# A change to a kernel

A Trainium2 kernel in raw Bass. Each change is traced through the code before it is run; then its result is given, and at the end why.

## The inputs

From the reference program:

~~~python
kernel_name = 'mk_prb_d1_jaxref_r4_b26716'
_drawn_inputs = setup_inputs
def setup_inputs(seed: int=0):
    np.random.seed(seed)
    _w = jnp.asarray
    def _L0_attn_setup():
        import jax, jax.numpy as jnp
        import numpy as np
        import math
        D_MODEL = 512
        NUM_HEADS = 16
        HEAD_DIM = D_MODEL // NUM_HEADS
        key = jax.random.key(seed)
        k_x, k_wqkv, k_bqkv, k_wo, k_bo = jax.random.split(key, 5)
        B, S = (2, 512)
        scale = 1.0 / math.sqrt(D_MODEL)
        return {'x': jax.random.normal(k_x, (B, S, D_MODEL), dtype=jnp.float32), 'w_qkv': jax.random.normal(k_wqkv, (3 * D_MODEL, D_MODEL), dtype=jnp.float32) * scale, 'b_qkv': jax.random.normal(k_bqkv, (3 * D_MODEL,), dtype=jnp.float32) * 0.01, 'w_out': jax.random.normal(k_wo, (D_MODEL, D_MODEL), dtype=jnp.float32) * scale, 'b_out': jax.random.normal(k_bo, (D_MODEL,), dtype=jnp.float32) * 0.01}
    _L0_attn_in = _L0_attn_setup()
    def _L0_ffn_setup():
        import jax, jax.numpy as jnp
        import numpy as np
        HIDDEN = 512
        INTER = 1408
        B, S = (2, 512)
        def _ternary(key, shape):
            return jax.random.randint(key, shape, -1, 2).astype(jnp.float32)
        key = jax.random.key(seed)
        ks = jax.random.split(key, 7)
        x = jax.random.normal(ks[0], (B, S, HIDDEN), dtype=jnp.float32)
        gate_w = _ternary(ks[1], (INTER, HIDDEN))
        up_w = _ternary(ks[2], (INTER, HIDDEN))
        down_w = _ternary(ks[3], (HIDDEN, INTER))
        gate_s = jax.random.uniform(ks[4], (INTER,), minval=0.01, maxval=0.1, dtype=jnp.float32)
        up_s = jax.random.uniform(ks[5], (INTER,), minval=0.01, maxval=0.1, dtype=jnp.float32)
        down_s = jax.random.uniform(ks[6], (HIDDEN,), minval=0.01, maxval=0.1, dtype=jnp.float32)
        return {'x': x, 'gate_w': gate_w, 'up_w': up_w, 'down_w': down_w, 'gate_s': gate_s, 'up_s': up_s, 'down_s': down_s}
    _L0_ffn_in = _L0_ffn_setup()
    _d = {'L0_attn_x': _L0_attn_in['x'], 'L0_attn_w_qkv': _L0_attn_in['w_qkv'], 'L0_attn_b_qkv': _L0_attn_in['b_qkv'], 'L0_attn_w_out': _L0_attn_in['w_out'], 'L0_attn_b_out': _L0_attn_in['b_out'], 'L0_ffn_gate_w': _L0_ffn_in['gate_w'], 'L0_ffn_up_w': _L0_ffn_in['up_w'], 'L0_ffn_down_w': _L0_ffn_in['down_w'], 'L0_ffn_gate_s': _L0_ffn_in['gate_s'], 'L0_ffn_up_s': _L0_ffn_in['up_s'], 'L0_ffn_down_s': _L0_ffn_in['down_s']}
    _x0 = _d['L0_attn_x']
    _d['L0_attn_x'] = jax.random.normal(jax.random.fold_in(jax.random.key(seed), 1), (16, 512, 512), dtype=_x0.dtype)
    del _x0
    return _d
def setup_inputs(seed=0):
    import zlib
    import numpy as np
    out = dict(_drawn_inputs(seed))
    spreads = {}
    factors = {'L0_attn_b_qkv': 8.0, 'L0_attn_b_out': 8.0}
    for name, (base, spread) in spreads.items():
        noise = np.random.default_rng([zlib.crc32(name.encode()), seed]).standard_normal(out[name].shape)
        drawn = base * np.exp(spread * noise) if base else spread * noise
        out[name] = jnp.asarray(drawn.astype(out[name].dtype))
    for name, factor in factors.items():
        out[name] = (out[name] * factor).astype(out[name].dtype)
    return out
~~~

## The kernel

This version passes the check below. Parts that the changes do not touch are left out, as marked.

~~~python
from contextlib import ExitStack
import concourse.bass as bass
from concourse import mybir
ACT = mybir.ActivationFunctionType
ALU = mybir.AluOpType
AX = mybir.AxisListType
F32 = mybir.dt.float32
F16 = mybir.dt.float16
I32 = mybir.dt.int32
D = 512
S = 512
NG = 4
HPG = 4
INTER = 1408
NI = INTER // 128
EPS = 1e-5
XS = 2.0 ** 11
WS = 2.0 ** 16
QS = 2.0 ** 7
PS = 2.0 ** 15
HS = 2.0 ** 4
MASK = -1.0e30
# ... lines 23 to 28 stand in the diff
    def __init__(self, nc, ctx):
        self.nc, self.ctx = nc, ctx
        self.kinds = {}
        self.items = {}
        self.sems, self.count = {}, {}
        self.token, self.done = {}, {}
        self.clock = {}
        self.bank_free = [(0.0, i, None) for i in range(6)]
        self.dma_clock = 0.0
    def sem(self, name):
        if name not in self.sems:
            self.sems[name] = self.ctx.enter_context(self.nc.semaphore(name))
            self.count[name] = 0
        return self.sems[name]
    def task(self, engine, kind, due, cost, makes, waits, issues, sem=None, takes=None, frees=None, bytes_=0):
        self.kinds.setdefault(engine, {}).setdefault(kind, []).append(
            (due, cost, makes, [w for w in waits if w is not None], issues, sem, takes, frees, bytes_))
    def start(self, engine, t):
        waits, takes = t[3], t[6]
        at = self.clock.get(engine, 0.0)
        for w in waits:
            if w not in self.done:
                return None
            at = max(at, self.done[w])
        if takes is not None:
            if not self.bank_free:
                return None
            at = max(at, min(self.bank_free)[0])
        return at
    def arrange(self):
# ... lines 59 to 61 left out
        while True:
            pick = None
            for e, kinds in self.kinds.items():
                at_engine = self.clock.get(e, 0.0)
                choice = None
                for k, n in heads[e].items():
# ... lines 68 to 70 left out
                    at = self.start(e, t)
# ... lines 72 to 80 left out
            _, at, e, k, (due, cost, makes, waits, issues, sem, takes, frees, bytes_) = pick
            heads[e][k] += 1
            tokens = [self.token[w] for w in waits]
            bank = None
            if takes is not None:
                free = min(self.bank_free)
                self.bank_free.remove(free)
                bank = bank_of[takes] = free[1]
                if free[2] is not None:
                    tokens.append(free[2])
            elif frees is not None:
                bank = bank_of[frees[0]]
            name = sem or "s_" + e
            by = 16 if bytes_ else 1
            self.sem(name)
            for i, issue in enumerate(issues):
                final = i == len(issues) - 1
                self.items.setdefault(e, []).append((tokens if i == 0 else [], issue, bank, name if final else None, by, (k, makes)))
            self.count[name] += by
            self.token[makes] = (name, self.count[name])
            self.clock[e] = at + cost
            end = at + cost + self.LAT
            if bytes_:
                self.dma_clock = max(self.dma_clock, at + 1.2) + bytes_
                end = self.dma_clock + 0.9
            self.done[makes] = end
            if frees is not None and frees[1]:
                self.bank_free.append((end, bank, self.token[makes]))
# ... lines 109 to 111 left out
    def play(self, engine, eng):
        reached = {}
        for tokens, issue, bank, sem, by, _ in self.items[engine]:
            need = {}
            for s, n in tokens:
                if n > reached.get(s, 0):
                    need[s] = max(need.get(s, 0), n)
            for s, n in need.items():
                eng.wait_ge(self.sems[s], n)
                reached[s] = n
            ins = issue(eng) if bank is None else issue(eng, bank)
            if sem is not None:
# ... lines 124 to 131 stand in the diff
        return [(2 * p + k, 3, 0)]
    if k < 4:
        return [(2 * p + k - 2, 2, 0), (2 * p + k - 2, 0, 384)]
    return [(2 * p, 1, 0), (2 * p + 1, 1, 256)]
def fast_path(nc, ctx, B, x, w_qkv, b_qkv, w_out, b_out, gate, up, down, gate_s, up_s, down_s, out):
    sb = lambda name, shape, dt: ctx.enter_context(nc.sbuf_tensor(name, shape, dt))
    plan = Plan(nc, ctx)
    DEBUG.append(plan)
    wqkv = sb("wqkv", [128, 2, 12, 4, 128], F16)
    wout = sb("wout", [128, 2, 4, 512], F16)
    wg = sb("wg", [128, NI, 4, 128], F16)
    wu = sb("wu", [128, NI, 4, 128], F16)
    wd = sb("wd", [128, NI, 512], F16)
    mask = sb("mask", [128, 512], F32)
    bout = sb("bout", [128, 512], F32)
    dsc = sb("dsc", [128, 512], F32)
    bq = sb("bq", [128, 12], F32)
    gus = sb("gus", [128, 2, NI], F32)
    gsh = sb("gsh", [128, NI], F32)
    cis = sb("cis", [128, NI], F32)
    half = sb("half", [128, 1], F32)
    xnT = [sb(f"xnT{i}", [128, 8, 512], F16) for i in range(2)]
    vv = sb("vv", [128, 2, 4, 512], F16)
    q32 = [sb(f"q32_{i}", [128, 512], F32) for i in range(2)]
# ... lines 156 to 164 stand in the diff
    fh = [sb(f"fh{i}", [128, 256], F32) for i in range(3)]
    ht = [sb(f"ht{i}", [128, 2, 256], F16) for i in range(4)]
    att = sb("att", [128, 2, 4, 512], F16)
    res = [sb(f"res{i}", [128, 512], F32) for i in range(4)]
    dtmp = sb("dtmp", [128, 512], F32)
    xin = [sb(f"xin{i}", [128, 512], F32) for i in range(2)]
    xs32 = sb("xs32", [128, 512], F32)
    xhl = [sb(f"xhl{i}", [128, 2, 512], F16) for i in range(2)]
    lst = [sb(f"lst{i}", [128, 12], F32) for i in range(2)]
    bank = [ctx.enter_context(nc.psum_tensor(f"bank{i}", [128, 512], F32)) for i in range(8)]
    dbank = bank[6:8]
    scratch = nc.dram_tensor("stack", [2, 4, 96, 2, 512], F16, kind="Internal").ap()
    def before(kind, n, *more):
        return (kind, n, *more) if n >= 0 else None
    def matmul_issues(products):
        return [lambda e, i, f=f, s=s, p=p, t=t: e.matmul(*f(i), start=s, stop=p, skip_group_check=True,
                                                          **({} if t is None else {"tile_position": t}))
                for f, s, p, t in products]
    MM = {512: 0.2135, 384: 0.160, 256: 0.107, 128: 0.0535}
    plan.task("pool", "setup", -99, 0.5, "mask0", [], [lambda e: e.memset(mask[:, :], 0.0)])
# ... lines 185 to 190 stand in the diff
                                    (bout[:, :], b_out.to_broadcast([128, 512])))):
        plan.task("sp", "small", -20, 0.6, ("small", n), [], [lambda e, dst=dst, src=src: e.dma_start(dst, src)],
                  sem=f"s_small{n}", bytes_=0.3)
    plan.task("pool", "setup", -99, 0.1, "bq", [("small", 0)], [lambda e: e.tensor_scalar(
        bq[:, :], bq[:, :], QS, 1.0, op0=ALU.mult, op1=ALU.mult)])
    plan.task("pool", "setup", -99, 0.1, "gsh", [("small", 1)], [lambda e: e.tensor_scalar(
        gsh[:, :], gus[:, 0], 0.5 / XS, 1.0, op0=ALU.mult, op1=ALU.mult)])
    plan.task("pool", "setup", -99, 0.1, "cis0", [("small", 1), ("small", 2)], [lambda e: e.tensor_tensor(
        cis[:, :], gus[:, 0], gus[:, 1], ALU.mult)])
    plan.task("pool", "setup", -99, 0.1, "cis", ["cis0"], [lambda e: e.tensor_scalar(
        cis[:, :], cis[:, :], 0.5 * HS / (XS * XS), 1.0, op0=ALU.mult, op1=ALU.mult)])
    plan.task("pool", "setup", -99, 0.5, "dsc", [("small", 3)], [lambda e: e.tensor_scalar(
        dsc[:, :], dsc[:, :], 1.0 / HS, 1.0, op0=ALU.mult, op1=ALU.mult)])
    slots = [xnT[1][:, 2 * i:2 * i + 2, :].rearrange("p a b -> p (a b)").bitcast(F32) for i in range(4)]
    slots += [res[i][:, :] for i in range(4)]
    chunks = []
    def stage(src, due):
        n = len(chunks)
        s = n % NST
        plan.task("sp", "weight", due - 2, 0.6, ("chunk", n), [chunks[n - NST] if n >= NST else None],
                  [lambda e: e.dma_start(slots[s], src)], sem=f"s_w{s}", bytes_=0.73)
        return n, slots[s]
    def load_split(key, src, hi, lo, due):
        n, sl = stage(src, due)
        chunks.append(key)
        plan.task("act", "weight", due, 0.52, ("hi", key), [("chunk", n)],
                  [lambda e: e.activation(hi, sl, ACT.Copy, scale=WS)])
        plan.task("dve", "weight", due, 0.6, key, [("hi", key)],
                  [lambda e: e.scalar_tensor_tensor(lo, sl, WS, hi, ALU.mult, ALU.subtract)])
    def load_plain(key, src, dst, due):
        n, sl = stage(src, due)
        chunks.append(key)
        if n % 2:
            plan.task("act", "weight", due, 0.52, key, [("chunk", n)], [lambda e: e.activation(dst, sl, ACT.Copy)])
        else:
            plan.task("dve", "weight", due, 0.34, key, [("chunk", n)], [lambda e: e.tensor_copy(dst, sl)])
    for k, m in enumerate((0, 4, 8, 9)):
        load_split(("wqkv", m), w_qkv[m], wqkv[:, 0, m].rearrange("p a b -> p (a b)"),
                   wqkv[:, 1, m].rearrange("p a b -> p (a b)"), -12 + k)
    def load_ffn(i, due):
        load_plain(("wg", i), gate[i], wg[:, i].rearrange("p a b -> p (a b)"), due)
        load_plain(("wu", i), up[i], wu[:, i].rearrange("p a b -> p (a b)"), due)
        load_plain(("wd", i), down[i], wd[:, i], due)
    order = [("f", 0), ("f", 1), 1, 5, ("f", 2), ("f", 3), 10, 11, ("f", 4), ("f", 5), 2, 6, ("f", 6), ("f", 7), 3, 7,
             ("f", 8), ("f", 9), ("f", 10)]
    for k, m in enumerate(order):
        due = -7 + 1.0 * k
        if isinstance(m, tuple):
            load_ffn(m[1], due)
        else:
            load_split(("wqkv", m), w_qkv[m], wqkv[:, 0, m].rearrange("p a b -> p (a b)"),
                       wqkv[:, 1, m].rearrange("p a b -> p (a b)"), due)
# ... lines 243 to 254 stand in the diff
            st[:, 8:9], st[:, 7:8], EPS, 1.0 / (XS * XS), op0=ALU.add, op1=ALU.mult)])
        plan.task("pool", "norm", d, 0.47, ("rs", n), [("var", n), "half"], [lambda e: e.tensor_tensor(
            st[:, 9:10], st[:, 8:9], half[:, :], ALU.pow)])
        plan.task("dve", "norm", d, 0.46, ("xs", n), [("rs", n), before("xl", n - 1)], [lambda e: e.tensor_scalar(
            xs32[:, :], xi[:, :], st[:, 6:7], st[:, 9:10], op0=ALU.subtract, op1=ALU.mult)])
        plan.task("pool", "norm", d, 0.59, ("xh", n), [("xs", n), before("xT", n - 2)], [lambda e: e.tensor_scalar(
            hl[:, 0], xs32[:, :], 1.0, 1.0, op0=ALU.mult, op1=ALU.mult)])
        plan.task("dve", "norm", d, 0.6, ("xl", n), [("xh", n)], [lambda e: e.tensor_tensor(
            hl[:, 1], xs32[:, :], hl[:, 0], ALU.subtract)])
        free = [("gu", b - 2, 2 * NI - 1), ("v", b - 2, 1, 1), ("qk", 4 * (b - 2) + 3, 1)] if b >= 2 else []
        if b == 1:
            free = last_in_slot[:4]
        dst = xnT[b % 2][:, :, 128 * t:128 * t + 128]
        plan.task("sp", "xT", d + 1, 0.6, ("xT", n), [("xl", n)] + free, [lambda e: e.dma_start_transpose(
            dst, hl[:, :, :].rearrange("p a b -> p (a b)"))], sem=f"s_xT{n % 2}", bytes_=0.9)
    def xn_ready(b):
        return [("xT", 4 * b + 2), ("xT", 4 * b + 3)]
    def qk(G, c):
        b, g = divmod(G, 4)
        m = g + 4 * c
        d = 10 * G - 7 + c
        xt = xnT[b % 2]
        prods = [(lambda i, wp=wp, xp=xp, kt=kt: (bank[i][:, :], wqkv[:, wp, m, kt], xt[:, 4 * xp + kt]),
                  kt == 0 and not wp and not xp, kt == 3 and wp == 1, None)
                 for kt in range(4) for wp, xp in ((0, 0), (0, 1), (1, 0))]
        plan.task("pe", "qk", d, 12 * MM[512], ("qk", G, c), [("wqkv", m)] + xn_ready(b), matmul_issues(prods),
                  takes=("qk", G, c))
        s = wide(("qk", G, c))
        plan.task("act", "wide", d + 1, 0.58, ("q32", G, c), [("qk", G, c), "bq", s[1]], [lambda e, i: e.activation(
            s[0][:, :], bank[i][:, :], ACT.Identity, bias=bq[:, m:m + 1], scale=QS / (XS * WS))],
            frees=(("qk", G, c), True))
        kp = qkp[G % 2]
        hi, lo = ((1, 0), (2, 3))[c]
        w = [before("sst", G - 2, k) for k in range(3)] if c == 0 else []
        plan.task("pool", "wide", d + 1.2, 0.59, ("qh", G, c), [("q32", G, c)] + w, [lambda e: e.tensor_scalar(
            kp[:, hi], s[0][:, :], 1.0, 1.0, op0=ALU.mult, op1=ALU.mult)])
        plan.task("pool", "wide", d + 1.2, 1.11, ("ql", G, c), [("qh", G, c)], [lambda e: e.tensor_tensor(
            kp[:, lo], s[0][:, :], kp[:, hi], ALU.subtract)])
        q32_free.append(("ql", G, c))
    q32_users, q32_free = [], []
    def wide(name):
        n = len(q32_users)
        q32_users.append(name)
        return q32[n % 2], q32_free[n - 2] if n >= 2 else None
    def stack(G):
        kp = qkp[G % 2]
        d = 10 * G - 4
        for blk, (a, step) in enumerate(((1, 1), (1, 2), (0, 2))):
            src = kp[:, a:a + step + 1:step, :]
            plan.task("sp", "stack", d, 0.6, ("sst", G, blk), [("ql", G, 0), ("ql", G, 1), before("stk", G - 2)],
                      [lambda e, src=src, blk=blk: e.dma_start(scratch[G % 2, :, 32 * blk:32 * blk + 32], src)],
                      sem=f"s_sst{blk}", bytes_=0.73)
        plan.task("sp", "stack", d, 0.6, ("stk", G), [("sst", G, blk) for blk in range(3)] + [before("s", U * (G - 1) - 1)],
                  [lambda e: e.dma_start(stk[G % 2][:, :, :, :], scratch[G % 2].rearrange("j r c t -> r j c t"))],
                  sem=f"s_stk{G % 2}", bytes_=2.2)
    def v(b, hf, tp):
        d = 40 * b + (-3 if hf == 0 else 6) + tp
        xt = xnT[b % 2]
        prods = [(lambda i, wp=wp, xp=xp, kt=kt, tl=tl: (
            bank[i][:, 256 * tl:256 * tl + 256], xt[:, 4 * xp + kt, 128 * (2 * tp + tl):128 * (2 * tp + tl) + 128],
            wqkv[:, wp, 8 + 2 * hf:10 + 2 * hf, kt]), kt == 0 and not wp and not xp, kt == 3 and xp == 1, None)
            for tl in range(2) for kt in range(4) for wp, xp in ((0, 0), (1, 0), (0, 1))]
        plan.task("pe", "v", d, 24 * MM[256], ("v", b, hf, tp), [("wqkv", 8 + 2 * hf), ("wqkv", 9 + 2 * hf)] + xn_ready(b),
                  matmul_issues(prods), takes=("v", b, hf, tp))
        psum = lambda i: bank[i][:, :].rearrange("p (a f) -> p a f", a=2)
        hi = vv[:, 0, 2 * tp:2 * tp + 2, 256 * hf:256 * hf + 256]
        lo = vv[:, 1, 2 * tp:2 * tp + 2, 256 * hf:256 * hf + 256]
        c = QS / (XS * WS)
        plan.task("act", "v", d + 1, 0.5, ("vh", b, hf, tp), [("v", b, hf, tp), before("av", 4 * (b - 1) + 2 * hf + 1)],
                  [lambda e, i: e.activation(hi, psum(i), ACT.Copy, scale=c)], frees=(("v", b, hf, tp), False))
        plan.task("dve", "v", d + 1.2, 0.6, ("vl", b, hf, tp), [("vh", b, hf, tp)], [lambda e, i: e.scalar_tensor_tensor(
            lo, psum(i), c, hi, ALU.mult, ALU.subtract)], frees=(("v", b, hf, tp), True))
    def unit(n):
# ... lines 328 to 334 stand in the diff
            for j, qt, off, w, c in tiles]
        plan.task("pe", "s", n, sum(MM[t[3]] for t in tiles), ("s", n), [("stk", G)], matmul_issues(prods), takes=("s", n))
        plan.task("dve", "max", n + 0.2, 1.042 * W / 1e3 + 0.075 * len(tiles), ("max", n),
                  [("s", n), "mask", before("hi", n - NP32), before("lo", n - NP32)],
                  [lambda e, i, off=off, w=w, c=c: e.tensor_tensor_reduce(
# ... lines 340 to 350 stand in the diff
            st_r[:, c0:c0 + nt], st_r[:, c0:c0 + nt], PS, None, op0=ALU.mult)])
        plan.task("act", "hi", n + 0.8, 0.833 * W / 1e3 + 0.19 * len(tiles), ("hi", n),
                  [("rec", n)] + [before("pt", 2 * G + j // 2 - 1, qt) for j, qt, off, w, c in tiles],
                  [lambda e, j=j, qt=qt, off=off, w=w, c=c: e.activation(
                      phl[qt][:, j % 2, 0], pb[:, off:off + w], ACT.Copy, scale=st_r[:, c:c + 1])
                   for j, qt, off, w, c in tiles])
        plan.task("dve", "lo", n + 1.2, 1.042 * W / 1e3 + 0.065 * len(tiles), ("lo", n), [("hi", n)],
                  [lambda e, j=j, qt=qt, off=off, w=w, c=c: e.scalar_tensor_tensor(
                      phl[qt][:, j % 2, 1], pb[:, off:off + w], st_r[:, c:c + 1], phl[qt][:, j % 2, 0],
                      ALU.mult, ALU.subtract) for j, qt, off, w, c in tiles])
        p, k = divmod(u, 5)
        for qt in {1: (3,), 3: (2, 0), 4: (1,)}.get(k, ()):
            nb = 4 * (qt + 1)
            plan.task("sp", "trans", n + 2, 0.6, ("pt", 2 * G + p, qt), [("lo", n), before("lo", n - 1), before("av", G - 1)],
                      [lambda e, qt=qt, nb=nb: e.dma_start_transpose(
                          pt[p][:, 12 * qt:12 * qt + nb, :], phl[qt][:, :, :, :].rearrange("p a b c -> p (a b c)"))],
                      sem=f"s_pt{qt}", bytes_=0.112 * nb)
    def av(G):
        b, g = divmod(G, 4)
        d = 10 * G + 13
        def moving(j, part, kt):
            jj = j % 2
            step = 12 + 2 * jj + part
            a = step * kt + 2 * jj + part + kt
            return pt[j // 2][:, a:a + step * (3 - kt) + 1:step, :]
        prods = [(lambda i, kt=kt, vp=vp, pp=pp, j=j: (
            bank[i][32 * j:32 * j + 32, 128 * kt:512], vv[:, vp, kt, 128 * g + 32 * j:128 * g + 32 * j + 32],
            moving(j, pp, kt)), kt == 0 and k == 0, kt == 3 and k == 2, (0, 32 * j))
            for kt in range(4) for k, (vp, pp) in enumerate(((0, 0), (1, 0), (0, 1))) for j in range(4)]
        plan.task("pe", "av", d, 2.35, ("av", G), [("pt", 2 * G + p, qt) for p in range(2) for qt in range(4)] + [
            ("vl", b, g // 2, 0), ("vl", b, g // 2, 1)], matmul_issues(prods), takes=("av", G))
        s = wide(("av", G))
        plan.task("act", "wide", d + 1, 0.58, ("a32", G), [("av", G), "bq", s[1]], [lambda e, i: e.activation(
            s[0][:, :], bank[i][:, :], ACT.Identity, bias=bq[:, 8 + g:9 + g], scale=1.0 / PS)], frees=(("av", G), True))
# ... lines 385 to 389 left out
    def residual(b, t):
        d = 40 * b + (18, 19, 34, 35)[t]
        w = [("y", b - 1, t)] if b else [last_in_slot[4 + t]]
        plan.task("sp", "res", d, 0.6, ("xr", b, t), w, [lambda e: e.dma_start(
            res[t][:, :], x[b, 128 * t:128 * t + 128, :])], sem=f"s_res{t}", bytes_=0.73)
        plan.task("pool", "res", d + 1, 1.22, ("res", b, t), [("xr", b, t), ("small", 4)], [lambda e: e.tensor_tensor(
            res[t][:, :], res[t][:, :], bout[:, :], ALU.add)])
    def o(b, t):
# ... lines 398 to 406 left out
        plan.task("sp", "y", d + 2, 0.6, ("y", b, t), [("oy", b, t)], [lambda e: e.dma_start(
            out[b, 128 * t:128 * t + 128, :], res[t][:, :])], sem=f"s_y{t}", bytes_=0.73)
    def ffn(b, c):
        hf, k = divmod(c, NI)
        f = 2 * NI * b + c
        d = 40 * b + 5 + 1.8 * c
        xt = xnT[b % 2]
        tt, hh, hs = ft[f % 3], fh[f % 3], ht[f % 4]
        prods = [(lambda i, z=z, w=w, kt=kt, xp=xp: (
            bank[i][:, 256 * z:256 * z + 256], w[:, k, kt], xt[:, 4 * xp + kt, 256 * hf:256 * hf + 256]),
            kt == 0 and xp == 0, kt == 3 and xp == 1, None)
            for z, w in enumerate((wg, wu)) for kt in range(4) for xp in range(2)]
        plan.task("pe", "gu", d, 16 * MM[256], ("gu", b, c), [("wg", k), ("wu", k)] + xn_ready(b), matmul_issues(prods),
                  takes=("gu", b, c))
        plan.task("act", "ffn", d + 0.8, 0.37, ("ft", f), [("gu", b, c), "gsh", before("fh", f - 3)], [lambda e, i: e.activation(
            tt[:, :], bank[i][:, 0:256], ACT.Tanh, scale=gsh[:, k:k + 1])], frees=(("gu", b, c), False))
        plan.task("dve", "ffn", d + 1, 0.34, ("fa", f), [("ft", f)], [lambda e, i: e.scalar_tensor_tensor(
            tt[:, :], tt[:, :], 1.0, bank[i][:, 0:256], ALU.add, ALU.mult)], frees=(("gu", b, c), False))
        plan.task("dve", "ffn", d + 1, 0.34, ("fh", f), [("fa", f), "cis", before("fl", f - 3)], [lambda e, i: e.scalar_tensor_tensor(
            hh[:, :], bank[i][:, 256:512], cis[:, k:k + 1], tt[:, :], ALU.mult, ALU.mult)], frees=(("gu", b, c), True))
        plan.task("pool", "ffn", d + 1.3, 0.37, ("fhh", f), [("fh", f), before("d", f - 4)], [lambda e: e.tensor_scalar(
            hs[:, 0], hh[:, :], 1.0, 1.0, op0=ALU.mult, op1=ALU.mult)])
        plan.task("pool", "ffn", d + 1.3, 0.63, ("fl", f), [("fhh", f)], [lambda e: e.tensor_tensor(
            hs[:, 1], hh[:, :], hs[:, 0], ALU.subtract)])
        prods = [(lambda i, tl=tl, pp=pp: (dbank[tl][:, :], hs[:, pp, 128 * tl:128 * tl + 128], wd[:, k]),
                  k == 0 and pp == 0, k == NI - 1 and pp == 1, None) for tl in range(2) for pp in range(2)]
        w = [before("dd", 2 * b + hf - 1, tl) for tl in range(2)] if k == 0 else []
        plan.task("pe", "dn", d + 3, 4 * MM[512], ("d", f), [("fl", f), ("wd", k)] + w,
                  [lambda e, g=g: g(e, 0) for g in matmul_issues(prods)])
        if k == NI - 1:
            for tl in range(2):
                t = 2 * hf + tl
                plan.task("dve", "dn", d + 4, 0.6, ("dd", 2 * b + hf, tl), [("d", f), "dsc"] + (
                    [("dy", *divmod(4 * b + t - 1, 4))] if 4 * b + t else []), [lambda e, tl=tl: e.tensor_tensor(
                        dtmp[:, :], dbank[tl][:, :], dsc[:, :], ALU.mult)])
                plan.task("pool", "dn", d + 4, 1.22, ("dy", b, t), [("dd", 2 * b + hf, tl), ("res", b, t)], [lambda e, t=t: e.tensor_tensor(
# ... lines 443 to 452 stand in the diff
            av(G - 1)
        stack(G)
    av(4 * B - 1)
    for b in range(B):
        for hf in range(2):
            for tp in range(2):
                v(b, hf, tp)
        for t in range(4):
            residual(b, t)
# ... lines 462 to 467 stand in the diff
        def _(eng):
            plan.play("pe", eng)
        @block.vector
        def _(eng):
            plan.play("dve", eng)
        @block.scalar
        def _(eng):
            plan.play("act", eng)
        @block.gpsimd
        def _(eng):
            plan.play("pool", eng)
        @block.sync
        def _(eng):
            plan.play("sp", eng)
# ... lines 482 to 487 stand in the diff
    import numpy as _np
    import concourse.bacc as _bacc
    from concourse import mybir as _mybir
    from concourse.bass_utils import run_bass_kernel_spmd as _run
    a = {n: _np.asarray(inputs[n]) for n in _INS}
    tiles = lambda w: w.reshape(w.shape[0] // 128, 128, 4, 128).transpose(0, 3, 2, 1).reshape(-1, 128, 512)
    cols = lambda s: s.reshape(-1, 128).T
    laid = {
        "x": a["L0_attn_x"],
        "w_qkv": tiles(a["L0_attn_w_qkv"]),
        "b_qkv": cols(a["L0_attn_b_qkv"]),
        "w_out": a["L0_attn_w_out"].T.reshape(4, 128, 512),
        "b_out": a["L0_attn_b_out"].reshape(1, 512),
        "gate": tiles(a["L0_ffn_gate_w"]),
        "up": tiles(a["L0_ffn_up_w"]),
        "down": a["L0_ffn_down_w"].T.reshape(11, 128, 512),
        "gate_s": cols(a["L0_ffn_gate_s"]),
        "up_s": cols(a["L0_ffn_up_s"]),
        "down_s": a["L0_ffn_down_s"].reshape(1, 512),
    }
    nc = _bacc.Bacc("TRN2", target_bir_lowering=False, num_devices=1)
    arrays, args = {}, []
    for name, v in laid.items():
        v = _np.ascontiguousarray(v)
        arrays[f"in_{name}_dram"] = v
        args.append(nc.dram_tensor(f"in_{name}_dram", v.shape, _mybir.dt.from_np(v.dtype), kind="ExternalInput").ap())
    args.append(nc.dram_tensor("out_0_dram", a["L0_attn_x"].shape, _mybir.dt.from_np(_np.dtype("float32")), kind="ExternalOutput").ap())
    fused_block(nc, *args)
    r = _run(nc, [arrays], core_ids=[0])
    return r.results[0]["out_0_dram"]
~~~

## The check

Each version is built for the chip and then run in the instruction-level simulator with its race detector on. The run must end, and the outputs must be finite and agree with the reference within bounds. A version can fail by a data race, a semaphore race, a deadlock, NaN or inf, wrong values, a read of memory that it has not written, or a refusal by the build. The simulator fills memory that was never written with NaN and refuses most reads of bytes that still belong to an earlier tile. The race detector takes semaphore waits and drains, with what follows from them, as order. Queue order serves between TensorE's matmuls and transposes, except in the row-tile case below; on another engine it does not order a compute instruction's write after an earlier compute instruction's read, whatever the distance. It also counts as data races, when nothing orders them, two engines on one PSUM bank and 32-partition quadrant, reads included; two matmuls from different row tiles of one tiling mode into one bank and quadrant; and two Pool instructions in which different Q7 cores both read or both write the same 16 partitions, the cores being counted from each operand's start partition. A wait on an engine's compute instruction covers its earlier compute instructions. Most reads of SBUF or PSUM bytes last written under another tensor's name are refused, padding included.

## Change 1, to the kernel above

~~~diff
--- before.py
+++ after.py
@@ -23,6 +23,7 @@
 U = 10
 NP32 = 5
 NST = 8
+NSTAT = 8
 DEBUG = []
 class Plan:
     LAT = 0.08
@@ -124,8 +125,13 @@
                 ins.then_inc(self.sems[sem], by)
 def fused_block(nc, x, w_qkv, b_qkv, w_out, b_out, gate, up, down, gate_s, up_s, down_s, out):
     B = x.shape[0]
+    args = (B, x, w_qkv, b_qkv, w_out, b_out, gate, up, down, gate_s, up_s, down_s, out)
     with ExitStack() as ctx:
-        fast_path(nc, ctx, B, x, w_qkv, b_qkv, w_out, b_out, gate, up, down, gate_s, up_s, down_s, out)
+        flag = fast_path(nc, ctx, *args)
+        general = nc.values_load(flag[0:1, 0:1], min_val=0, max_val=3)
+    with nc.If(general > 0), ExitStack() as ctx:
+        general_path(nc, ctx, *args)
+    nc.end_ifs()
 def segs(u):
     p, k = divmod(u, 5)
     if k < 2:
@@ -156,9 +162,15 @@
     qkp = [sb(f"qkp{i}", [128, 4, 512], F16) for i in range(2)]
     stk = [sb(f"stk{i}", [96, 4, 2, 512], F16) for i in range(2)]
     p32 = [sb(f"p32_{i}", [128, 512], F32) for i in range(NP32)]
-    st_m = sb("st_m", [128, 2 * 16], F32)
-    st_s = sb("st_s", [128, 2 * 16], F32)
-    st_r = sb("st_r", [128, 2 * 16], F32)
+    st_m = sb("st_m", [128, 2 * NSTAT], F32)
+    st_s = sb("st_s", [128, 2 * NSTAT], F32)
+    st_r = sb("st_r", [128, 2 * NSTAT], F32)
+    miss = sb("miss", [128, 3 * NI], F16)
+    large = sb("large", [128, 3 * NI], F16)
+    most = sb("most", [128, 20], F32)
+    ones = sb("ones", [128, 1], F32)
+    flag = sb("flag", [1, 4], F32)
+    flag_i = sb("flag_i", [1, 1], I32)
     phl = [sb(f"phl{i}", [128, 2, 2, 128 * (i + 1)], F16) for i in range(4)]
     pt = [sb(f"pt{i}", [128, 52, 128], F16) for i in range(2)]
     ft = [sb(f"ft{i}", [128, 256], F32) for i in range(3)]
@@ -185,6 +197,7 @@
     plan.task("pool", "setup", -99, 0.3, "mask", ["mask0"], [lambda e: e.affine_select(
         out=mask[:, 384:512], in_=mask[:, 384:512], compare_op=ALU.is_ge, fill=MASK, base=0,
         pattern=[[-1, 128]], channel_multiplier=1)])
+    plan.task("pool", "setup", -99, 0.1, "ones", [], [lambda e: e.memset(ones[:, :], 1.0)])
     plan.task("pool", "setup", -99, 0.1, "half", [], [lambda e: e.memset(half[:, :], -0.5)])
     for n, (dst, src) in enumerate(((bq[:, :], b_qkv), (gus[:, 0], gate_s), (gus[:, 1], up_s),
                                     (dsc[:, :], down_s.to_broadcast([128, 512])),
@@ -243,12 +256,56 @@
     for k in range(4):
         load_split(("wout", k), w_out[k], wout[:, 0, k], wout[:, 1, k], 14 + k)
     last_in_slot = [max((n, c) for n, c in enumerate(chunks) if n % NST == s)[1] for s in range(NST)]
+    def check_plain(n, d):
+        src, w16 = [(gate, wg), (up, wu), (down, wd)][n // NI][0][n % NI], (wg, wu, wd)[n // NI][:, n % NI]
+        if n < 2 * NI:
+            w16 = w16.rearrange("p a b -> p (a b)")
+        sl, xi, free = xin_take(("check", n))
+        key = (("wg", "wu", "wd")[n // NI], n % NI)
+        plan.task("sp", "xin", d - 3, 0.6, ("again", n), [free], [lambda e: e.dma_start(xi[:, :], src)],
+                  sem=f"s_xin{sl}", bytes_=0.73)
+        plan.task("dve", "check", d, 0.67, ("check", n), [("again", n), key], [lambda e: e.scalar_tensor_tensor(
+            xi[:, :], xi[:, :], 1.0, w16, ALU.mult, ALU.not_equal, accum_out=miss[:, n:n + 1])])
+        plan.task("dve", "check", d, 0.6, ("large", n), [], [lambda e: e.tensor_reduce(
+            large[:, n:n + 1], w16, AX.X, ALU.max, apply_absolute_value=True)])
+    def check_most(n, key, src, d):
+        plan.task("dve", "check", d, 0.6, ("most", n), [key], [lambda e: e.tensor_reduce(
+            most[:, n:n + 1], src, AX.X, ALU.max, apply_absolute_value=True)])
+    def check_end(d):
+        col = lambda a, b=None: most[:, a:(b or a + 1)]
+        def op(name, cost, waits, issue):
+            plan.task("dve", "check", d, cost, name, waits, [issue])
+        op("c_v", 0.1, [("most", n) for n in range(19)] + [("xs", 4 * B - 2)], lambda e: e.tensor_reduce(flag_p[:, 1:2], col(8, 12), AX.X, ALU.max))
+        op("c_o", 0.1, ["c_v"], lambda e: e.tensor_reduce(flag_p[:, 2:3], col(12, 16), AX.X, ALU.max))
+        op("c_vo", 0.1, ["c_v", "c_o"], lambda e: e.tensor_scalar(flag_p[:, 1:3], flag_p[:, 1:3], WS / 1024, None, op0=ALU.is_ge))
+        op("c_w", 0.1, ["c_vo"], lambda e: e.tensor_scalar(col(0, 16), col(0, 16), WS / 2, None, op0=ALU.is_gt))
+        op("c_b", 0.1, ["c_w"], lambda e: e.tensor_scalar(col(16), col(16), 128 * QS, None, op0=ALU.is_gt))
+        op("c_h", 0.1, ["c_b"], lambda e: e.tensor_scalar(col(17), col(17), 0.5 * 65504 / (XS * XS * D * D), None, op0=ALU.is_gt))
+        op("c_d", 0.1, ["c_h"], lambda e: e.tensor_scalar(col(18), col(18), 1.0 / HS, None, op0=ALU.is_gt))
+        op("c_m", 0.1, ["c_d"], lambda e: e.tensor_reduce(col(19), col(0, 19), AX.X, ALU.add))
+        op("c_l", 0.1, [("large", n) for n in range(3 * NI)], lambda e: e.tensor_scalar(large[:, :], large[:, :], 1.0, None, op0=ALU.is_gt))
+        op("c_e", 0.1, ["c_l"] + [("check", n) for n in range(3 * NI)], lambda e: e.tensor_tensor(miss[:, :], miss[:, :], large[:, :], ALU.add))
+        op("c_n", 0.1, ["c_e"], lambda e: e.tensor_reduce(flag_p[:, 0:1], miss[:, :], AX.X, ALU.add))
+        op("c_s", 0.1, ["c_m", "c_n"], lambda e: e.tensor_tensor(flag_p[:, 0:1], flag_p[:, 0:1], col(19), ALU.add))
+        plan.task("pe", "check", d, 0.1, "c_p", ["c_s", "ones"], [lambda e, i: e.matmul(
+            bank[i][0:1, 0:3], ones[:, :], flag_p[:, 0:3], start=True, stop=True)], takes="c_p")
+        plan.task("dve", "check", d, 0.1, "c_f", ["c_p"], [
+            lambda e, i: e.tensor_scalar(flag[:, 0:1], bank[i][0:1, 0:1], 0.5, None, op0=ALU.is_gt),
+            lambda e, i: e.tensor_scalar(flag[:, 1:3], bank[i][0:1, 1:3], 0.5, None, op0=ALU.is_lt)], frees=("c_p", True))
+        op("c_g", 0.1, ["c_f"], lambda e: e.tensor_reduce(flag[:, 3:4], flag[:, 0:3], AX.X, ALU.add))
+        op("c_i", 0.1, ["c_g"], lambda e: e.tensor_copy(flag_i[:, :], flag[:, 3:4]))
+    flag_p = lst[0]
+    xin_users = []
+    def xin_take(name):
+        n = len(xin_users)
+        xin_users.append(name)
+        return n % 2, xin[n % 2], xin_users[n - 2] if n >= 2 else None
     def norm(b, t):
         n = 4 * b + t
         d = 40 * b - 24 + 3 * t if b else -20 + t
-        xi, st, hl = xin[n % 2], lst[n % 2], xhl[n % 2]
-        plan.task("sp", "xin", d - 3, 0.6, ("xin", n), [before("xs", n - 2)],
-                  [lambda e: e.dma_start(xi[:, :], x[b, 128 * t:128 * t + 128, :])], sem=f"s_xin{n % 2}", bytes_=0.73)
+        (sl, xi, free), st, hl = xin_take(("xs", n)), lst[n % 2], xhl[n % 2]
+        plan.task("sp", "xin", d - 3, 0.6, ("xin", n), [free],
+                  [lambda e: e.dma_start(xi[:, :], x[b, 128 * t:128 * t + 128, :])], sem=f"s_xin{sl}", bytes_=0.73)
         plan.task("dve", "norm", d, 0.6, ("bn", n), [("xin", n)], [lambda e: e.bn_stats(st[:, 0:6], xi[:, :])])
         plan.task("dve", "norm", d, 0.08, ("bna", n), [("bn", n)], [lambda e: e.bn_aggr(st[:, 6:8], st[:, 0:6])])
         plan.task("dve", "norm", d, 0.07, ("var", n), [("bna", n)], [lambda e: e.tensor_scalar(
@@ -328,7 +385,7 @@
         G, u = divmod(n, U)
         st = stk[G % 2]
         pb = p32[n % NP32]
-        tiles = [(j, qt, off, 128 * (qt + 1), 2 * (n % 16) + k) for k, (j, qt, off) in enumerate(segs(u))]
+        tiles = [(j, qt, off, 128 * (qt + 1), 2 * (n % NSTAT) + k) for k, (j, qt, off) in enumerate(segs(u))]
         W = sum(t[3] for t in tiles)
         prods = [(lambda i, j=j, qt=qt, off=off, w=w: (
             bank[i][:, off:off + w], st[:, j, 0, 128 * qt:128 * qt + 128], st[:, j, 1, 0:w]), True, True, None)
@@ -340,11 +397,11 @@
                       out=pb[:, off:off + w], in0=bank[i][:, off:off + w], in1=mask[:, 512 - w:512],
                       scale=-(32.0 ** -0.5) / (QS * QS), scalar=3.0e38, op0=ALU.add, op1=ALU.min,
                       accum_out=st_m[:, c:c + 1]) for j, qt, off, w, c in tiles], frees=(("s", n), True))
-        plan.task("act", "exp", n + 0.5, 0.833 * W / 1e3 + 0.28 * len(tiles), ("exp", n), [("max", n), before("lo", n - 16)],
+        plan.task("act", "exp", n + 0.5, 0.833 * W / 1e3 + 0.28 * len(tiles), ("exp", n), [("max", n), before("lo", n - NSTAT)],
                   [lambda e, off=off, w=w, c=c: e.activation(
                       pb[:, off:off + w], pb[:, off:off + w], ACT.Exp, bias=st_m[:, c:c + 1], scale=-1.0,
                       accum_out=st_s[:, c:c + 1]) for j, qt, off, w, c in tiles])
-        c0, nt = 2 * (n % 16), len(tiles)
+        c0, nt = 2 * (n % NSTAT), len(tiles)
         plan.task("dve", "rec", n + 0.7, 0.08, ("rc", n), [("exp", n)], [lambda e: e.reciprocal(
             st_r[:, c0:c0 + nt], st_s[:, c0:c0 + nt])])
         plan.task("dve", "rec", n + 0.7, 0.07, ("rec", n), [("rc", n)], [lambda e: e.tensor_scalar(
@@ -443,10 +500,17 @@
                     res[t][:, :], res[t][:, :], dtmp[:, :], ALU.add)])
     for n in range(4 * U * B):
         unit(n)
+    checks = list(range(3 * NI))
+    per = -(-len(checks) // max(1, B - 3))
     for G in range(4 * B):
         if G % 4 == 0:
+            b = G // 4
             for t in range(4):
-                norm(G // 4, t)
+                norm(b, t)
+            if b >= 2 or b == B - 1:
+                for k in range(per if b < B - 1 else len(checks)):
+                    if checks:
+                        check_plain(checks.pop(0), 40 * b - 10 + 10 * k)
         qk(G, 0)
         qk(G, 1)
         if G:
@@ -462,6 +526,13 @@
             o(b, t)
         for c in range(2 * NI):
             ffn(b, c)
+    for n in range(16):
+        w = (wqkv[:, 0, n].rearrange("p a b -> p (a b)"), ("wqkv", n)) if n < 12 else (wout[:, 0, n - 12], ("wout", n - 12))
+        check_most(n, w[1], w[0], 40 * (B - 1) + n)
+    check_most(16, "bq", bq[:, :], 40 * B)
+    check_most(17, "cis", cis[:, :], 40 * B)
+    check_most(18, "dsc", dsc[:, :], 40 * B)
+    check_end(40 * B)
     plan.arrange()
     with nc.Block() as block:
         @block.tensor
@@ -482,6 +553,180 @@
             for t in range(4):
                 s, n = plan.token["y", B - 1, t]
                 eng.wait_ge(plan.sems[s], n)
+    return flag_i
+def general_path(nc, ctx, B, x, w_qkv, b_qkv, w_out, b_out, gate, up, down, gate_s, up_s, down_s, out):
+    sb = lambda name, shape, dt=F32: ctx.enter_context(nc.sbuf_tensor("g_" + name, shape, dt))
+    pe, dve, act, pool, sp = nc.tensor, nc.vector, nc.scalar, nc.gpsimd, nc.sync
+    loads = ctx.enter_context(nc.semaphore("g_loads"))
+    xt = sb("x", [128, 4, 512])
+    xn = sb("xn", [128, 4, 512])
+    xnT = sb("xnT", [128, 4, 512])
+    qkT = sb("qkT", [128, 8, 512])
+    v = sb("v", [128, 4, 512])
+    at = sb("at", [128, 4, 512])
+    atT = sb("atT", [128, 4, 512])
+    wt = [sb(f"wt{i}", [128, 4, 512]) for i in range(2)]
+    wo = sb("wo", [128, 4, 512])
+    wi = [sb(f"wi{i}", [128, 512]) for i in range(3)]
+    sc = sb("sc", [128, 512])
+    pr = sb("pr", [128, 512])
+    prT = sb("prT", [128, 4, 128])
+    qz = sb("qz", [128, 128])
+    hid = sb("hid", [128, 512])
+    th = sb("th", [128, 512])
+    ident = sb("ident", [128, 128])
+    head = sb("head", [128, 4])
+    st = sb("st", [128, 16])
+    bq = sb("bq", [128, 12])
+    gs = sb("gs", [128, NI])
+    us = sb("us", [128, NI])
+    gh = sb("gh", [128, NI])
+    bo = sb("bo", [128, 512])
+    ds = sb("ds", [128, 512])
+    ps = [ctx.enter_context(nc.psum_tensor(f"g_ps{i}", [128, 512], F32)) for i in range(8)]
+    loaded = [0]
+    def load(dst, src):
+        sp.dma_start(dst, src).then_inc(loads, 16)
+        loaded[0] += 16
+    def step():
+        if loaded[0]:
+            sp.wait_ge(loads, loaded[0])
+            loaded[0] = 0
+            nc.all_engine_barrier()
+            sp.sem_clear(loads)
+        nc.all_engine_barrier()
+    def product(o, pairs):
+        for n, (w, m) in enumerate(pairs):
+            pe.matmul(o, w, m, start=n == 0, stop=n == len(pairs) - 1)
+    load(bq[:, :], b_qkv)
+    load(gs[:, :], gate_s)
+    load(us[:, :], up_s)
+    load(bo[:, :], b_out.to_broadcast([128, 512]))
+    load(ds[:, :], down_s.to_broadcast([128, 512]))
+    for k in range(4):
+        load(wo[:, k], w_out[k])
+    pool.memset(ident[:, :], 0.0)
+    pool.memset(head[:, :], 1.0)
+    pool.memset(st[:, 15:16], -0.5)
+    step()
+    pool.affine_select(out=ident[:, :], in_=ident[:, :], compare_op=ALU.not_equal, fill=1.0, base=0,
+                       pattern=[[-1, 128]], channel_multiplier=1)
+    pool.affine_select(out=head[:, :], in_=head[:, :], compare_op=ALU.is_ge, fill=0.0, base=0,
+                       pattern=[[-32, 4]], channel_multiplier=1)
+    dve.tensor_scalar(gh[:, :], gs[:, :], 0.5, None, op0=ALU.mult)
+    step()
+    pool.affine_select(out=head[:, :], in_=head[:, :], compare_op=ALU.is_ge, fill=0.0, base=31,
+                       pattern=[[32, 4]], channel_multiplier=-1)
+    step()
+    with nc.Fori(0, B) as b:
+        for t in range(4):
+            load(xt[:, t], x[b, 128 * t:128 * t + 128, :])
+        step()
+        for t in range(4):
+            dve.bn_stats(st[:, 0:6], xt[:, t])
+            step()
+            dve.bn_aggr(st[:, 6:8], st[:, 0:6])
+            step()
+            dve.tensor_scalar(st[:, 8:9], st[:, 7:8], EPS, None, op0=ALU.add)
+            step()
+            pool.tensor_tensor(st[:, 9:10], st[:, 8:9], st[:, 15:16], ALU.pow)
+            step()
+            dve.tensor_scalar(xn[:, t], xt[:, t], st[:, 6:7], st[:, 9:10], op0=ALU.subtract, op1=ALU.mult)
+            step()
+        for t in range(4):
+            for k in range(4):
+                pe.matmul(ps[t][:, 128 * k:128 * k + 128], xn[:, t, 128 * k:128 * k + 128], ident[:, :], start=True, stop=True)
+        step()
+        for t in range(4):
+            dve.tensor_copy(xnT[:, :, 128 * t:128 * t + 128], ps[t][:, :].rearrange("p (k c) -> p k c", k=4))
+        step()
+        for m in range(8):
+            load(wt[0][:, 0], w_qkv[m])
+            step()
+            product(ps[0][:, :], [(wt[0][:, 0, 128 * k:128 * k + 128], xnT[:, k]) for k in range(4)])
+            step()
+            act.activation(qkT[:, m], ps[0][:, :], ACT.Identity, bias=bq[:, m:m + 1])
+        for m in range(4):
+            load(wt[0][:, m], w_qkv[8 + m])
+        step()
+        for t in range(4):
+            for m in range(4):
+                product(ps[t][:, 128 * m:128 * m + 128], [
+                    (xnT[:, k, 128 * t:128 * t + 128], wt[0][:, m, 128 * k:128 * k + 128]) for k in range(4)])
+        step()
+        for t in range(4):
+            dve.tensor_copy(v[:, t], ps[t][:, :])
+        step()
+        for h in range(16):
+            g, j = divmod(h, 4)
+            for t in range(4):
+                dve.tensor_scalar(qz[:, :], qkT[:, g, 128 * t:128 * t + 128], head[:, j:j + 1], None, op0=ALU.mult)
+                step()
+                product(ps[0][:, :], [(qz[:, :], qkT[:, 4 + g])])
+                step()
+                act.activation(sc[:, :], ps[0][:, :], ACT.Copy, scale=32.0 ** -0.5)
+                step()
+                pool.affine_select(out=sc[:, :], in_=sc[:, :], compare_op=ALU.is_ge, fill=-3.0e38, base=128 * t,
+                                   pattern=[[-1, 512]], channel_multiplier=1)
+                step()
+                dve.tensor_reduce(st[:, 10:11], sc[:, :], AX.X, ALU.max, negate=True)
+                step()
+                act.activation(pr[:, :], sc[:, :], ACT.Exp, bias=st[:, 10:11], accum_out=st[:, 11:12])
+                step()
+                dve.reciprocal(st[:, 12:13], st[:, 11:12])
+                step()
+                dve.tensor_scalar(pr[:, :], pr[:, :], st[:, 12:13], None, op0=ALU.mult)
+                step()
+                for k in range(4):
+                    pe.matmul(ps[1][:, 128 * k:128 * k + 128], pr[:, 128 * k:128 * k + 128], ident[:, :], start=True, stop=True)
+                step()
+                dve.tensor_copy(prT[:, :, :], ps[1][:, :].rearrange("p (k c) -> p k c", k=4))
+                step()
+                product(ps[2][:, 0:32], [(prT[:, k], v[:, k, 32 * h:32 * h + 32]) for k in range(4)])
+                step()
+                dve.tensor_copy(at[:, t, 32 * h:32 * h + 32], ps[2][:, 0:32])
+        step()
+        for t in range(4):
+            for k in range(4):
+                pe.matmul(ps[t][:, 128 * k:128 * k + 128], at[:, t, 128 * k:128 * k + 128], ident[:, :], start=True, stop=True)
+        step()
+        for t in range(4):
+            for k in range(4):
+                dve.tensor_scalar(atT[:, k, 128 * t:128 * t + 128], ps[t][:, 128 * k:128 * k + 128], bq[:, 8 + k:9 + k], None, op0=ALU.add)
+            pool.tensor_tensor(xt[:, t], xt[:, t], bo[:, :], ALU.add)
+        step()
+        for t in range(4):
+            product(ps[t][:, :], [(atT[:, k, 128 * t:128 * t + 128], wo[:, k]) for k in range(4)])
+        step()
+        for t in range(4):
+            dve.tensor_tensor(xt[:, t], ps[t][:, :], xt[:, t], ALU.add)
+        for i in range(NI):
+            load(wi[0][:, :], gate[i])
+            load(wi[1][:, :], up[i])
+            load(wi[2][:, :], down[i])
+            step()
+            product(ps[4][:, :], [(wi[0][:, 128 * k:128 * k + 128], xnT[:, k]) for k in range(4)])
+            product(ps[5][:, :], [(wi[1][:, 128 * k:128 * k + 128], xnT[:, k]) for k in range(4)])
+            step()
+            act.activation(th[:, :], ps[4][:, :], ACT.Tanh, scale=gh[:, i:i + 1])
+            step()
+            dve.tensor_scalar(th[:, :], th[:, :], 1.0, gh[:, i:i + 1], op0=ALU.add, op1=ALU.mult)
+            step()
+            dve.tensor_tensor(th[:, :], ps[4][:, :], th[:, :], ALU.mult)
+            step()
+            dve.scalar_tensor_tensor(hid[:, :], ps[5][:, :], us[:, i:i + 1], th[:, :], ALU.mult, ALU.mult)
+            step()
+            for t in range(4):
+                pe.matmul(ps[t][:, :], hid[:, 128 * t:128 * t + 128], wi[2][:, :], start=i == 0, stop=i == NI - 1)
+            step()
+        for t in range(4):
+            dve.tensor_tensor(sc[:, :], ps[t][:, :], ds[:, :], ALU.mult)
+            step()
+            pool.tensor_tensor(xt[:, t], xt[:, t], sc[:, :], ALU.add)
+            step()
+        for t in range(4):
+            load(out[b, 128 * t:128 * t + 128, :], xt[:, t])
+        step()
 _INS = ["L0_attn_x", "L0_attn_w_qkv", "L0_attn_b_qkv", "L0_attn_w_out", "L0_attn_b_out", "L0_ffn_gate_w",
         "L0_ffn_up_w", "L0_ffn_down_w", "L0_ffn_gate_s", "L0_ffn_up_s", "L0_ffn_down_s"]
 def kernel(**inputs):
~~~

### Trace

1. The hunks in order.
- `NSTAT = 8` is new.
- `fused_block` takes a flag tile from `fast_path`, loads it with `values_load`, and puts `general_path` under `nc.If(general > 0)`.
- `st_m`, `st_s` and `st_r` shrink from 32 to 16 columns. `miss`, `large` (F16), `most`, `ones`, `flag` (F32) and `flag_i` (I32) are new.
- A Pool memset fills `ones`.
- `check_plain`, `check_most` and `check_end` are new. `norm` takes its `xin` slot through `xin_take` and uses semaphores `s_xin{sl}`.
- `unit` uses `n % NSTAT`, and `exp` waits for `lo` of n-8.
- The main loop places 33 plain checks; 19 `most` checks and the final reduction follow.
- `general_path` has its own tensors, eight PSUM banks and semaphore `g_loads`.

2. Does the fast path still fit? Bytes per partition: `wqkv` 24576, `wout` 8192, `wg`+`wu`+`wd` 33792, `mask`+`bout`+`dsc` 6144, the small `bq`, `gus`, `gsh`, `cis`, `half` 228. That is 72932. `xnT` 16384, `vv` 8192, `q32` 4096, `qkp` 8192, `stk` 16384, `p32` 10240 bring it to 136420. The three statistics tiles add 192 and the new tiles 66+66+80+4+16+4 = 236, giving 136848. `phl` 10240, `pt` 26624, `ft`+`fh` 6144, `ht` 4096, `att` 8192, `res` 8192, `dtmp` 2048, `xin` 4096, `xs32` 2048, `xhl` 4096, `lst` 96 give 212720. The Trainium skill's SBUF page gives about 208 KiB usable, 212992 bytes. The raw total leaves 272.

3. Could padding break that sum? With each tensor rounded to 32 bytes, the small old tiles add 92, the two `lst` add 32, and the new tiles become 96+96+96+32+32+32 = 384, which is 148 more. 212720+92+32+148 = 212992, exactly the limit. The fit is tight under that rounding, but not exceeded.

4. Halved statistics ring. For n=8 the columns are 0 and 1; n=0 used column 0. `max(8)` writes `st_m` and waits for `lo(3)`. `lo(3)` follows `hi(3)`, `rec(3)` and `exp(3)`, and `exp(3)` stands after `exp(0)` in the ACT list, so the read of `st_m` is past. `exp(8)` writes `st_s` after `("lo", 0)`, which follows `rc(0)`. `rc(8)` writes `st_r` after `exp(8)`, hence after `hi(0)` and `lo(0)`. The last trip, n=639, has the same distances to 634 and 631. No race.

5. `xin` sharing. B=16, so `per` = ceil(33/13) = 3. Users 0 to 11 are `xs` 0 to 11; users 12, 13 and 14 are checks 0 to 2; `norm` 12 is user 15, slot 1. Its load waits for user 13, `check 1`, the last reader of slot 1. The DMA semaphore follows the slot, and each slot has one load in flight, so 16-step counts stay unambiguous.

6. `lst` and slot parity now part: does `bn(12)`, writing `lst[0]`, still follow `xs(10)`? The old wait on `xs(n-2)` is gone. `xin(12)` waits for `check 1`; its `again 1` waited for user 11, `xs(11)`, a DVE instruction after `xs(10)`. So it is covered.
`bn(13)` writes `lst[1]` and needs `xs(11)`. `xin(13)` waits for `check 2`, whose load waited only for `check 0`. But SP issued `again 1` after waiting for `xs(11)`, and `xin(13)` stands later in the same SP kind. Its completion therefore implies that wait. `norm` 14 has user 15, `xs(12)`, and is direct. Each later batch up to b=12 repeats this with three checks; then the list is empty. `xhl` keeps `before("xT", n - 2)`.

7. Plain checks. `check` waits for `("again", n)` and the weight key; it writes `xi` in place, element on element, and `miss[:, n:n+1]`. `large` has no wait of its own, but follows `check n` in the same DVE kind, where the wait on the key was already made. Columns are disjoint. All 33 of `miss` and `large` are written, by batch 12, before `c_l` and `c_e` read them.

8. Low-precision refusal? `large` takes a maximum and rounds nothing that matters. `miss` is an F16 accumulator of 0/1 comparisons, up to 512, exact in F16. Whether the builder objects to an F16 `accum_out` is not decided by printed code; the Trainium skill states only a rejection of int32 for accumulator reads. `c_n` sums into F32. This stays the main residual risk.

9. `check_end`. `flag_p` is `lst[0]`, and `c_v` waits for `("xs", 4 * B - 2)`, norm 62, the last even one. Its columns 0:6 are therefore free. `c_v` and `c_o` fill columns 1 and 2, and `c_n` fills column 0 after waiting for `c_e`, which stands after all of them on DVE. `most` columns 0 to 18 are written before `c_m` reads them. Each in-place step names its predecessor.

10. PSUM and PE. `c_p` takes a bank through the plan, so the previous holder's token is waited for. `ones` [128,1] against `flag_p[:, 0:3]` [128,3], both F32, give [1,3] in one bank. DVE reads it after `c_p` with a single PSUM input. `flag[:, 0:3]` is written by two instructions; the increment is on the second, and a wait on it covers the first. `c_g` and `c_i` follow by waits. The dependencies point only to earlier work, so no cycle appears; the added checks never hold a bank while waiting on a later check, since `c_f` needs only `c_p`.

11. Which branch runs? Gate, up and down weights are ternary, exact in F16, so `miss` is 0; the maximum is 1, not above 1. Projection weights have spread 0.044, with maxima near 0.25, below 0.5. In F16 scaled form that is about 16000, finite. Per partition the V and output maxima exceed 1/1024, so both `is_lt` flags are 0. Biases, at 0.08 spread, are far below 128. `cis` is at most 0.01·8/2^22 = 1.91e-8 against 32752/2^40 = 2.98e-8. `down_s` is at most 0.1, below 1. So `flag_i` = 0, inside 0..3, and the general body is skipped.

12. Is the load of `flag_i` ordered after `c_i`? It stands outside `nc.Block()`, after its exit. No semaphore wait on `c_i` is printed; the order rests on the block's closing synchronisation, which is not printed code. The result itself is written under the name `flag_i` before the load, and `out` is complete through the SP waits on `y`.

13. `general_path` must still build. Its tensors are about 90 KiB in the large ones plus some 22 KiB of smaller ones, after the first stack is released, and its eight one-bank PSUM tensors likewise. Pool operations touch SBUF only, matmuls write at most 512 F32 columns, and DVE instructions carry at most one PSUM input each. Barriers stand within the skipped branch for every engine alike, and `sem_clear` stands between barriers.

14. Weighing. The riskiest new access is `bn(n)` into `lst` after the direct wait on `xs(n-2)` vanished; `again 1` waiting for `xs(11)` on SP closes it. Remaining doubts are the exact SBUF fit, the F16 `accum_out`, and the block exit before `values_load`. None shows a failure, so the forecast is a pass.

Verdict before the run: it passes the check (chance of passing: 77 in 100).

### Result

The version was refused by the build.

~~~text
AssertionError: ran out of SBUF while allocating tensor xhl1 (dt.float16[128, 2, 512]); need 2048B, have 2016B (base=227328, top=229344)
  line 760, in kernel: fused_block(nc, *args)
  line 130, in fused_block: flag = fast_path(nc, ctx, *args)
  line 184, in fast_path: xhl = [sb(f"xhl{i}", [128, 2, 512], F16) for i in range(2)]
  line 143, in <lambda>: sb = lambda name, shape, dt: ctx.enter_context(nc.sbuf_tensor(name, shape, dt))
~~~

## Why change 1 failed

Another version passed the same check. Against the failing version (the hunks that bear on the fault; 2 others are left out):

~~~diff
--- before.py
+++ after.py
@@ -151,26 +151,23 @@
     mask = sb("mask", [128, 512], F32)
     bout = sb("bout", [128, 512], F32)
     dsc = sb("dsc", [128, 512], F32)
-    bq = sb("bq", [128, 12], F32)
-    gus = sb("gus", [128, 2, NI], F32)
-    gsh = sb("gsh", [128, NI], F32)
-    cis = sb("cis", [128, NI], F32)
-    half = sb("half", [128, 1], F32)
+    small = sb("small", [128, 144], F32)
+    parts = [0]
+    def carve(n):
+        parts[0] += n
+        return small[:, parts[0] - n:parts[0]]
+    bq, gsh, gus, cis, half, ones = (carve(n) for n in (12, NI, NI, NI, 1, 1))
+    st_m, st_s, st_r, most, fl = (carve(n) for n in (2 * NSTAT, 2 * NSTAT, 2 * NSTAT, 20, 5))
+    lst = [carve(10) for _ in range(2)]
+    flag, flag_i = fl[0:1, 0:4], fl[0:1, 4:5].bitcast(I32)
     xnT = [sb(f"xnT{i}", [128, 8, 512], F16) for i in range(2)]
     vv = sb("vv", [128, 2, 4, 512], F16)
     q32 = [sb(f"q32_{i}", [128, 512], F32) for i in range(2)]
     qkp = [sb(f"qkp{i}", [128, 4, 512], F16) for i in range(2)]
     stk = [sb(f"stk{i}", [96, 4, 2, 512], F16) for i in range(2)]
     p32 = [sb(f"p32_{i}", [128, 512], F32) for i in range(NP32)]
-    st_m = sb("st_m", [128, 2 * NSTAT], F32)
-    st_s = sb("st_s", [128, 2 * NSTAT], F32)
-    st_r = sb("st_r", [128, 2 * NSTAT], F32)
-    miss = sb("miss", [128, 3 * NI], F16)
-    large = sb("large", [128, 3 * NI], F16)
-    most = sb("most", [128, 20], F32)
-    ones = sb("ones", [128, 1], F32)
-    flag = sb("flag", [1, 4], F32)
-    flag_i = sb("flag_i", [1, 1], I32)
+    counts = sb("counts", [128, 2, 3 * NI], F16)
+    miss, large = counts[:, 0], counts[:, 1]
     phl = [sb(f"phl{i}", [128, 2, 2, 128 * (i + 1)], F16) for i in range(4)]
     pt = [sb(f"pt{i}", [128, 52, 128], F16) for i in range(2)]
     ft = [sb(f"ft{i}", [128, 256], F32) for i in range(3)]
@@ -182,7 +179,6 @@
     xin = [sb(f"xin{i}", [128, 512], F32) for i in range(2)]
     xs32 = sb("xs32", [128, 512], F32)
     xhl = [sb(f"xhl{i}", [128, 2, 512], F16) for i in range(2)]
-    lst = [sb(f"lst{i}", [128, 12], F32) for i in range(2)]
     bank = [ctx.enter_context(nc.psum_tensor(f"bank{i}", [128, 512], F32)) for i in range(8)]
     dbank = bank[6:8]
     scratch = nc.dram_tensor("stack", [2, 4, 96, 2, 512], F16, kind="Internal").ap()
@@ -199,17 +195,17 @@
         pattern=[[-1, 128]], channel_multiplier=1)])
     plan.task("pool", "setup", -99, 0.1, "ones", [], [lambda e: e.memset(ones[:, :], 1.0)])
     plan.task("pool", "setup", -99, 0.1, "half", [], [lambda e: e.memset(half[:, :], -0.5)])
-    for n, (dst, src) in enumerate(((bq[:, :], b_qkv), (gus[:, 0], gate_s), (gus[:, 1], up_s),
+    for n, (dst, src) in enumerate(((bq[:, :], b_qkv), (gsh, gate_s), (gus, up_s),
                                     (dsc[:, :], down_s.to_broadcast([128, 512])),
                                     (bout[:, :], b_out.to_broadcast([128, 512])))):
         plan.task("sp", "small", -20, 0.6, ("small", n), [], [lambda e, dst=dst, src=src: e.dma_start(dst, src)],
                   sem=f"s_small{n}", bytes_=0.3)
     plan.task("pool", "setup", -99, 0.1, "bq", [("small", 0)], [lambda e: e.tensor_scalar(
         bq[:, :], bq[:, :], QS, 1.0, op0=ALU.mult, op1=ALU.mult)])
-    plan.task("pool", "setup", -99, 0.1, "gsh", [("small", 1)], [lambda e: e.tensor_scalar(
-        gsh[:, :], gus[:, 0], 0.5 / XS, 1.0, op0=ALU.mult, op1=ALU.mult)])
     plan.task("pool", "setup", -99, 0.1, "cis0", [("small", 1), ("small", 2)], [lambda e: e.tensor_tensor(
-        cis[:, :], gus[:, 0], gus[:, 1], ALU.mult)])
+        cis[:, :], gsh[:, :], gus[:, :], ALU.mult)])
+    plan.task("pool", "setup", -99, 0.1, "gsh", ["cis0"], [lambda e: e.tensor_scalar(
+        gsh[:, :], gsh[:, :], 0.5 / XS, 1.0, op0=ALU.mult, op1=ALU.mult)])
     plan.task("pool", "setup", -99, 0.1, "cis", ["cis0"], [lambda e: e.tensor_scalar(
         cis[:, :], cis[:, :], 0.5 * HS / (XS * XS), 1.0, op0=ALU.mult, op1=ALU.mult)])
     plan.task("pool", "setup", -99, 0.5, "dsc", [("small", 3)], [lambda e: e.tensor_scalar(
~~~

The message reports an SBUF overflow: `xhl1` needs 2048 bytes per partition and 2016 remain. With each tensor rounded up to 32 bytes, the tensors allocated before `xhl1` take 210816. The reported `base=227328` then puts the first tensor at 16512, so 229344 − 16512 = 212832 bytes are available. The rounding and that start are inferred; they fit the message.

The passing kernel needs 212800 bytes by the same count and has 32 to spare. The change saves 192 in `st_m`, `st_s` and `st_r`. It adds 384 for `miss`, `large`, `most`, `ones`, `flag` and `flag_i`, each of the six holding 80 bytes or less. The need becomes 212992, which is 160 too many. `xhl1` is refused first, and the two `lst` tensors would have followed.

The repair packs the small tensors into `small = sb("small", [128, 144], F32)` (576 bytes instead of 832). It also joins two into `counts` (160 instead of 192). That gives 212704, a real cure with 128 to spare. `gsh, gus` drop the second stored copy, which needs the reordered `gsh` task. The two hunks left out are not among those that bear on the fault.

The rule is the allocator's limit. The number comes from the message; the Trainium skill's SBUF page gives only about 208 KiB.

On a chip. The build refuses this version, so no program exists and nothing reaches a chip.

The trace in hindsight. Step 3 went wrong. It reached "212720+92+32+148 = 212992, exactly the limit" and closed with "The fit is tight under that rounding, but not exceeded." The sum is right. What was assumed is that the whole of 212992 is usable, though the page behind it says "≈208 KiB".

The message leaves 212832, 160 less, and the builder's extra reserve is not in the printed lines. The same rounding on the old kernel gives 212800, so the code showed 192 bytes of growth on a kernel already within 192 bytes of the nominal ceiling. A total with zero margin called for a forecast of refusal or at least a much lower chance of passing.

Step 14 did list "the exact SBUF fit" as a doubt but ranked it with others. The reasoning about `xin_take`, the statistics ring and `check_end` shows no error on recount, but its conclusions are not run in the failing version. Step 8's doubt about the F16 `accum_out` is answered by the passing version, which keeps F16 in `counts`.

To carry over. When a change adds several tiny SBUF tensors to a nearly full kernel, add up both versions with each tensor rounded to 32 bytes. Treat a total that only equals the nominal 208 KiB as a likely refusal, since the allocator may reserve a little more.
